# Moving the adapter low-part splits from the vector engine to GpSimd, with tile 0's weight splits and matmuls reordered

A Trainium2 kernel in raw Bass, reviewed for correctness before it was run.

## The reference

~~~python
import numpy as np
import jax
import jax.numpy as jnp
def _softmax(x, axis=-1):
    return jax.nn.softmax(x, axis=axis)
def _gelu(x):
    return jax.nn.gelu(x, approximate=True)
def _silu(x):
    return jax.nn.silu(x)
def _sigmoid(x):
    return jax.nn.sigmoid(x)
def _layernorm(x, axis=-1, eps=1e-05):
    m = jnp.mean(x, axis=axis, keepdims=True)
    v = jnp.var(x, axis=axis, keepdims=True)
    return (x - m) / jnp.sqrt(v + eps)
def _scatter_add(tgt, idx, src, axis=0):
    return tgt.at[idx].add(src)
def _segment_sum(src, seg, n):
    return jax.ops.segment_sum(src, seg, n)
kernel_name = 'mk_cond_resid_d2_seqx_r8_4ebedf'
def setup_inputs(seed: int=0):
    np.random.seed(seed)
    _w = jnp.asarray
    def _rec_inputs():
        import jax
        import jax.numpy as jnp
        _rk = jax.random.key(seed)
        x = 7.22e-05 + 1 * jax.random.normal(jax.random.fold_in(_rk, 1), (64, 32, 512), jnp.float32)
        _lenS = 32 - jax.random.randint(jax.random.fold_in(_rk, 7), (64,), 0, max(1, 32 // 4) + 1, jnp.int32)
        _lenS2 = 32 - jax.random.randint(jax.random.fold_in(_rk, 8), (64,), 0, max(1, 32 // 4) + 1, jnp.int32)
        itok_B_2_6 = jax.random.randint(jax.random.fold_in(_rk, 11), (64,), 2, 7, jnp.int32)
        itok_B_0_15 = jax.random.randint(jax.random.fold_in(_rk, 12), (64,), 0, 16, jnp.int32)
        return (x, itok_B_2_6, itok_B_0_15)
    x, itok_B_2_6, itok_B_0_15 = _rec_inputs()
    def _L0_cond_setup():
        import jax, jax.numpy as jnp
        import numpy as np
        B, N, H, F = (4, 64, 512, 1376)
        L, R, RANK = (1, 16, 16)
        SCALE = 0.5
        key = jax.random.key(seed)
        ks = jax.random.split(key, 12)
        nrm = lambda k, shape, fan: jax.random.normal(k, shape, jnp.float32) * fan ** (-0.5)
        inp = {'x': jax.random.normal(ks[0], (B, N, H), jnp.float32), 'W_gate': nrm(ks[1], (F, H), H), 'W_up': nrm(ks[2], (F, H), H), 'W_down': nrm(ks[3], (H, F), F), 'A_gate': nrm(ks[4], (L, R, RANK, H), H), 'B_gate': nrm(ks[5], (L, R, F, RANK), RANK), 'A_up': nrm(ks[6], (L, R, RANK, H), H), 'B_up': nrm(ks[7], (L, R, F, RANK), RANK), 'A_down': nrm(ks[8], (L, R, RANK, F), F), 'B_down': nrm(ks[9], (L, R, H, RANK), RANK), 'lora_indices': jax.random.randint(ks[10], (B,), 0, R), 'layer_idx': 0}
        return inp
    _L0_cond_all = _L0_cond_setup()
    _L0_cond_in = {k: v for k, v in _L0_cond_all.items() if k in ('W_gate', 'W_up', 'W_down', 'A_gate', 'B_gate', 'A_up', 'B_up', 'A_down', 'B_down')}
    del _L0_cond_all
    def _L1_cond_setup():
        import jax, jax.numpy as jnp
        import numpy as np
        B, C, T = (64, 32, 512)
        S, D = (16, 32)
        key = jax.random.key(seed)
        k1, k2, k3 = jax.random.split(key, 3)
        x = jax.random.normal(k1, (B, C, T), dtype=jnp.float32)
        condition = jax.random.randint(k2, (B,), 0, S, dtype=jnp.int64)
        bound = float(np.sqrt(6.0 / C))
        weights = jax.random.uniform(k3, (S, C, D), dtype=jnp.float32, minval=-bound, maxval=bound)
        return {'x': x, 'condition': condition, 'weights': weights}
    _L1_cond_all = _L1_cond_setup()
    _L1_cond_in = {k: v for k, v in _L1_cond_all.items() if k in ('weights',)}
    del _L1_cond_all
    return {'x': x, 'itok_B_2_6': itok_B_2_6, 'itok_B_0_15': itok_B_0_15, 'L0_cond_W_gate': _L0_cond_in['W_gate'], 'L0_cond_W_up': _L0_cond_in['W_up'], 'L0_cond_W_down': _L0_cond_in['W_down'], 'L0_cond_A_gate': _L0_cond_in['A_gate'], 'L0_cond_B_gate': _L0_cond_in['B_gate'], 'L0_cond_A_up': _L0_cond_in['A_up'], 'L0_cond_B_up': _L0_cond_in['B_up'], 'L0_cond_A_down': _L0_cond_in['A_down'], 'L0_cond_B_down': _L0_cond_in['B_down'], 'L1_cond_weights': _L1_cond_in['weights']}
def reference(x, itok_B_2_6, itok_B_0_15, L0_cond_W_gate, L0_cond_W_up, L0_cond_W_down, L0_cond_A_gate, L0_cond_B_gate, L0_cond_A_up, L0_cond_B_up, L0_cond_A_down, L0_cond_B_down, L1_cond_weights):
    import jax
    import jax.numpy as jnp
    def _L0_cond_ref(x, W_gate, W_up, W_down, A_gate, B_gate, A_up, B_up, A_down, B_down, lora_indices, layer_idx):
        import jax, jax.numpy as jnp
        import numpy as np
        B, N, H, F = (4, 64, 512, 1376)
        L, R, RANK = (1, 16, 16)
        SCALE = 0.5
        def lora_add(base, inp, A, B):
            Ab = A[layer_idx][lora_indices]
            Bb = B[layer_idx][lora_indices]
            t = jnp.einsum('bri,bni->bnr', Ab, inp)
            return base + jnp.einsum('bor,bnr->bno', Bb, t) * SCALE
        gate = lora_add(jnp.einsum('bnh,fh->bnf', x, W_gate), x, A_gate, B_gate)
        up = lora_add(jnp.einsum('bnh,fh->bnf', x, W_up), x, A_up, B_up)
        act = jax.nn.silu(gate) * up
        down = lora_add(jnp.einsum('bnf,hf->bnh', act, W_down), act, A_down, B_down)
        return down
    def _L1_cond_ref(x, condition, weights):
        import jax, jax.numpy as jnp
        import numpy as np
        B, C, T = (64, 32, 512)
        S, D = (16, 32)
        W = weights[condition]
        return jnp.einsum('bct,bcd->bdt', x, W)
    x = x + _L0_cond_ref(x, L0_cond_W_gate, L0_cond_W_up, L0_cond_W_down, L0_cond_A_gate, L0_cond_B_gate, L0_cond_A_up, L0_cond_B_up, L0_cond_A_down, L0_cond_B_down, itok_B_2_6, 0)
    x = x + _L1_cond_ref(x, itok_B_0_15, L1_cond_weights)
    return x
_drawn_inputs = setup_inputs
def setup_inputs(seed=0):
    import zlib
    import numpy as np
    out = dict(_drawn_inputs(seed))
    spreads = {}
    factors = {}
    for name, (base, spread) in spreads.items():
        noise = np.random.default_rng([zlib.crc32(name.encode()), seed]).standard_normal(out[name].shape)
        drawn = base * np.exp(spread * noise) if base else spread * noise
        out[name] = jnp.asarray(drawn.astype(out[name].dtype))
    for name, factor in factors.items():
        out[name] = (out[name] * factor).astype(out[name].dtype)
    return out
~~~

## The kernel before

This version passed the check below.

~~~python
from contextlib import ExitStack
import concourse.bass as bass
from concourse import mybir
F32 = mybir.dt.float32
F32R = mybir.dt.float32r
I32 = mybir.dt.int32
ALU = mybir.AluOpType
ACT = mybir.ActivationFunctionType
P = 128
SEQS, CH, H = 64, 32, 512
F = 1376
ADAPTERS, RANK = 16, 16
LORA_SCALE = 0.5
TILE_SEQS = P // CH
TILES = SEQS // TILE_SEQS
KH = H // P
RR = TILE_SEQS * RANK
SECTIONS = [(0, F - 1024), (F - 1024, 512), (F - 512, 512)]
NS = len(SECTIONS)
SECTION_CHUNKS = [[(c, min(P, c0 + n - c)) for c in range(c0, c0 + n, P)] for c0, n in SECTIONS]
CHUNKS = [c for chunks in SECTION_CHUNKS for c in chunks]
FIRST_CHUNK = [sum(map(len, SECTION_CHUNKS[:s])) for s in range(NS + 1)]
SHORT = next(i for i, (_, n) in enumerate(CHUNKS) if n < P)
NC = len(CHUNKS)
TC = 2 * RR
A_GU = KH * 2 * RANK
A_ROW = A_GU + NC * RANK
B_ROW = 2 * F + H
WD = H + RR
HALF = WD // 2
HALVES = [slice(0, HALF), slice(HALF, H)]
PIECE = 1024
SLOTS = 5
X_SLOT = 3
WARMING = 14
def weight_pieces():
    pieces = [(m, s, k) for s in range(NS) for m in ("gate", "up") for k in range(0, KH, 2)]
    c = 0
    while c < NC:
        n = 1 if c == SHORT or c + 1 in (SHORT, NC) else 2
        pieces.append(("down", c, n))
        c += n
    return pieces
PIECES = weight_pieces()
GU_PIECES = sum(m != "down" for m, _, _ in PIECES)
def pieces_to(m, s, k):
    return PIECES.index((m, s, k - k % 2)) + 1
def pieces_to_chunk(c):
    return next(i for i, (m, at, n) in enumerate(PIECES) if m == "down" and at <= c < at + n) + 1
def build(nc, x, xT, w_gate, w_up, w_down, a_rows, b_rows, mix_rows, which, mult, lane, out):
    with ExitStack() as ctx:
        def sb(name, shape, dt=F32):
            return ctx.enter_context(nc.sbuf_tensor(name, shape, dt))
        def bank(name):
            return ctx.enter_context(nc.psum_tensor(name, [P, 512], F32))
        def sem(name):
            return ctx.enter_context(nc.semaphore(name))
        w_cols = {"gate": KH * (F + TC), "up": KH * F}
        w_hi = {m: sb(f"w_{m}_hi", [P, w_cols[m]], F32R) for m in ("gate", "up")}
        w_lo = {m: sb(f"w_{m}_lo", [P, w_cols[m]], F32R) for m in ("gate", "up")}
        wd_hi = sb("wd_hi", [P, NC, WD], F32R)
        wd_lo = sb("wd_lo", [P, NC, WD], F32R)
        landing = sb("landing", [P, SLOTS, PIECE])
        a_raw = sb("a_raw", [P, TILE_SEQS, A_ROW])
        b_raw = sb("b_raw", [RR, B_ROW])
        b_gu = sb("b_gu", [P, 2 * F], F32R)
        b_dn = sb("b_dn", [P, H], F32R)
        xT_raw = sb("xT_raw", [P, KH * P])
        xT_hi = sb("xT_hi", [P, KH * P], F32R)
        xT_lo = sb("xT_lo", [P, KH * P], F32R)
        x_sb, out_sb = landing[:, X_SLOT, 0:H], landing[:, X_SLOT, H:2 * H]
        t_gu = sb("t_gu", [P, 2, 2 * RR])
        t_dn = sb("t_dn", [P, 2 * RR])
        tT_hi = sb("tT_hi", [P, 2, P], F32R)
        tT_lo = sb("tT_lo", [P, 2, P], F32R)
        tdT_hi = sb("tdT_hi", [P, P], F32R)
        tdT_lo = sb("tdT_lo", [P, P], F32R)
        act = [sb(f"act{i}", [P, 512]) for i in range(2)]
        actT_hi = sb("actT_hi", [P, NC, P], F32R)
        actT_lo = sb("actT_lo", [P, NC, P], F32R)
        mix_raw = sb("mix_raw", [P, CH])
        mix_w = sb("mix_w", [P, P])
        ident = sb("ident", [P, P])
        mask = sb("mask", [P, RR])
        which_sb = sb("which_sb", [P, TILES, TILE_SEQS + 2], I32)
        mult_sb = sb("mult_sb", [P, TILE_SEQS + 2], I32)
        lane_sb = sb("lane_sb", [P, TILE_SEQS + 2], I32)
        scaled = sb("scaled", [P, TILES, TILE_SEQS + 2], I32)
        rows = sb("rows", [P, TILES, TILE_SEQS + 2], I32)
        waited = sb("waited", [1, 1], I32)
        rows_now = sb("rows_now", [P, TILE_SEQS + 1], I32)
        mix_rows_now = sb("mix_rows_now", [P, 1], I32)
        ps_gate = [bank(f"ps_gate{i}") for i in range(2)]
        ps_up = [bank(f"ps_up{i}") for i in range(2)]
        ps_down = [bank(f"ps_down{i}") for i in range(2)]
        ps_turn = bank("ps_turn")
        ps_misc = bank("ps_misc")
        last_mix = [ps_misc, ps_up[1]]
        w_landed = [sem(f"w_landed{i}") for i in range(SLOTS)]
        which_landed = sem("which_landed")
        xT_landed = sem("xT_landed")
        x_landed = sem("x_landed")
        a_landed = sem("a_landed")
        b_landed = sem("b_landed")
        mix_landed = sem("mix_landed")
        stored = sem("stored")
        ident_zeroed = sem("ident_zeroed")
        ident_ready = sem("ident_ready")
        mask_zeroed = sem("mask_zeroed")
        mask_ready = sem("mask_ready")
        scaled_ready = sem("scaled_ready")
        rows_ready = sem("rows_ready")
        rows_copied = sem("rows_copied")
        mix_rows_copied = sem("mix_rows_copied")
        w_hi_ready = sem("w_hi_ready")
        xT_hi_ready = sem("xT_hi_ready")
        a_gu_hi_ready = sem("a_gu_hi_ready")
        b_gu_hi_ready = sem("b_gu_hi_ready")
        a_dn_hi_ready = sem("a_dn_hi_ready")
        b_dn_hi_ready = sem("b_dn_hi_ready")
        tT_hi_ready = sem("tT_hi_ready")
        tdT_hi_ready = sem("tdT_hi_ready")
        silu_ready = sem("silu_ready")
        actT_hi_ready = sem("actT_hi_ready")
        w_ready = sem("w_ready")
        xT_ready = sem("xT_ready")
        a_gu_ready = sem("a_gu_ready")
        b_gu_ready = sem("b_gu_ready")
        a_dn_ready = sem("a_dn_ready")
        b_dn_ready = sem("b_dn_ready")
        t_gu_ready = sem("t_gu_ready")
        tT_ready = sem("tT_ready")
        t_dn_ready = sem("t_dn_ready")
        tdT_ready = sem("tdT_ready")
        act_ready = sem("act_ready")
        actT_ready = sem("actT_ready")
        mix_ready = sem("mix_ready")
        h_ready = sem("h_ready")
        out_ready = sem("out_ready")
        t_done = sem("t_done")
        xT_used = sem("xT_used")
        section_done = sem("section_done")
        t_turned = sem("t_turned")
        td_turned = sem("td_turned")
        act_turned = sem("act_turned")
        down_done = sem("down_done")
        down_lora_done = sem("down_lora_done")
        mix_done = sem("mix_done")
        def w_at(w, m, s, k, ks=1, with_a=False):
            c0, n = SECTIONS[s]
            extra = TC if m == "gate" else 0
            step = n + (extra if s == 0 else 0)
            at = KH * (c0 + (extra if s else 0)) + k * step
            part = w[:, at:at + ks * step].rearrange("p (k c) -> p k c", c=step)
            return part if with_a else part[:, :, 0:n]
        def a_part(w):
            n = SECTIONS[0][1]
            return w_at(w, "gate", 0, 0, KH, with_a=True)[:, :, n:n + TC].rearrange("p k (q c) -> p q k c", q=TILE_SEQS)
        t_ps = slice(SECTIONS[0][1], SECTIONS[0][1] + TC)
        def b_section(b, s):
            c0, n = SECTIONS[s]
            return b.rearrange("p (g f) -> p g f", g=2)[:, :, c0:c0 + n]
        def slot_view(n):
            m, at, k = PIECES[n]
            slot = landing[:, n % SLOTS, :]
            if m == "down":
                rows_, cols = CHUNKS[at][1], k
                return (slot[0:rows_, 0:cols * H].rearrange("p (c n) -> p c n", n=H),
                        lambda part: {"hi": wd_hi, "lo": wd_lo}[part][0:rows_, at:at + cols, 0:H])
            return (slot[:, 0:2 * SECTIONS[at][1]].rearrange("p (k c) -> p k c", k=2),
                    lambda part: w_at({"hi": w_hi, "lo": w_lo}[part][m], m, at, k, 2))
        def turned(s):
            c, sizes = FIRST_CHUNK[s], [n for _, n in SECTION_CHUNKS[s]]
            whole = sizes.count(P)
            parts = [(P, c, whole, ps_turn[:, 0:whole * P].rearrange("p (c n) -> p c n", n=P))]
            if whole < len(sizes):
                parts.append((sizes[-1], c + whole, 1, ps_turn[0:sizes[-1], whole * P:(whole + 1) * P]
                              .rearrange("p (c n) -> p c n", n=P)))
            return parts
        block = ctx.enter_context(nc.Block())
        @block.sync
        def _(sp):
            def load_xT(t):
                sp.dma_start(xT_raw[:, :], xT[bass.ds(t * P, P), :]).then_inc(xT_landed, 16)
            def load_x(t):
                sp.dma_start(x_sb[:, :], x[bass.ds(t * P, P), :]).then_inc(x_landed, 16)
            def store(t):
                sp.wait_ge(out_ready, t + 1)
                sp.dma_start(out[bass.ds(t * P, P), :], out_sb[:, :]).then_inc(stored, 16)
            sp.dma_start(which_sb[:, :, :], which).then_inc(which_landed, 16)
            sp.dma_start(mult_sb[:, :], mult).then_inc(which_landed, 16)
            sp.dma_start(lane_sb[:, :], lane).then_inc(which_landed, 16)
            load_xT(0)
            for n, (m, at, k) in enumerate(PIECES):
                if n == GU_PIECES + 2:
                    sp.wait_ge(xT_ready, 1)
                    load_xT(1)
                if n >= SLOTS:
                    sp.wait_ge(w_ready, n - SLOTS + 1)
                raw, _ = slot_view(n)
                if m == "down":
                    f0, rows_ = CHUNKS[at]
                    src = w_down[f0:f0 + k * rows_, :].rearrange("(c p) n -> p c n", p=rows_)
                else:
                    c0, cols = SECTIONS[at]
                    src = {"gate": w_gate, "up": w_up}[m][:, KH * c0 + k * cols:KH * c0 + (k + 2) * cols]\
                        .rearrange("p (k c) -> p k c", k=2)
                sp.dma_start(raw, src).then_inc(w_landed[n % SLOTS], 16)
            sp.wait_ge(w_ready, max(n for n in range(len(PIECES)) if n % SLOTS == X_SLOT) + 1)
            load_x(0)
            with sp.Fori(2, TILES) as t:
                sp.wait_ge(xT_ready, t)
                load_xT(t)
                store(t - 2)
                load_x(t - 1)
            store(TILES - 2)
            load_x(TILES - 1)
            for half, cols in enumerate(HALVES):
                sp.wait_ge(out_ready, TILES + half)
                sp.dma_start(out[(TILES - 1) * P:TILES * P, cols], out_sb[:, cols]).then_inc(stored, 16)
            sp.wait_ge(stored, 16 * (TILES + 1))
        @block.gpsimd
        def _(pool):
            pool.memset(ident[:, :], 0.0).then_inc(ident_zeroed, 1)
            pool.wait_ge(ident_zeroed, 1)
            pool.affine_select(out=ident[:, :], in_=ident[:, :], compare_op=ALU.not_equal, fill=1.0, base=0,
                               pattern=[[-1, P]], channel_multiplier=1).then_inc(ident_ready, 1)
            pool.wait_ge(rows_ready, 1)
            def indirect_after(semaphore, value):
                pool.wait_ge(semaphore, value)
                pool.tensor_tensor(waited[:, :], lane_sb[0:1, 0:1], lane_sb[0:1, 0:1], ALU.add)
            def gathers(t, first=False):
                if not first:
                    pool.wait_ge(a_dn_ready, t)
                    pool.wait_ge(b_dn_ready, t)
                now = rows[:, bass.ds(t, 1), :].rearrange("p o c -> p (o c)")
                pool.tensor_copy(rows_now[:, :], now[:, 0:TILE_SEQS + 1])\
                    .then_inc(rows_copied, 1)
                indirect_after(rows_copied, t + 1)
                for q in range(TILE_SEQS):
                    pool.indirect_dma_start(
                        a_raw[:, q, :], None, a_rows,
                        bass.IndirectOffsetOnAxis(ap=rows_now[:, q:q + 1], axis=0)).then_inc(a_landed, 16)
                if not first:
                    pool.wait_ge(w_ready, len(PIECES) - 2)
                pool.indirect_dma_start(
                    b_raw[:, :], None, b_rows,
                    bass.IndirectOffsetOnAxis(ap=rows_now[0:RR, TILE_SEQS:TILE_SEQS + 1], axis=0))\
                    .then_inc(b_landed, 16)
                if not first:
                    pool.wait_ge(mix_ready, t)
                pool.tensor_copy(mix_rows_now[:, :], now[:, TILE_SEQS + 1:TILE_SEQS + 2]).then_inc(mix_rows_copied, 1)
                indirect_after(mix_rows_copied, t + 1)
                pool.indirect_dma_start(
                    mix_raw[:, :], None, mix_rows,
                    bass.IndirectOffsetOnAxis(ap=mix_rows_now[:, :], axis=0))\
                    .then_inc(mix_landed, 16)
            gathers(0, first=True)
            with pool.Fori(1, TILES) as t:
                gathers(t)
        @block.scalar
        def _(sc):
            def hi(dst, src):
                return nc.scalar.activation(dst, src, ACT.Copy)
            def split_x(t, first=False):
                sc.wait_ge(xT_landed, 16 * (t + 1))
                if not first:
                    sc.wait_ge(xT_used, t)
                hi(xT_hi[:, :], xT_raw[:, :]).then_inc(xT_hi_ready, 1)
            def split_a_gu(t, first=False):
                sc.wait_ge(a_landed, 16 * TILE_SEQS * (t + 1))
                if not first:
                    sc.wait_ge(t_done, t)
                hi(a_part(w_hi["gate"]), a_raw[:, :, 0:A_GU].rearrange("p q (k c) -> p q k c", k=KH)).then_inc(a_gu_hi_ready, 1)
            def split_b_section(s):
                sc.wait_ge(b_landed, 16)
                hi(b_section(b_gu[0:RR, :], s), b_section(b_raw[:, 0:2 * F], s)).then_inc(b_gu_hi_ready, 1)
            def split_b_gu(t):
                sc.wait_ge(b_landed, 16 * (t + 1))
                sc.wait_ge(section_done, NS * t)
                hi(b_gu[0:RR, :], b_raw[:, 0:2 * F]).then_inc(b_gu_hi_ready, 1)
            def split_weights(n0, n1):
                for n in range(n0, n1):
                    raw, to = slot_view(n)
                    sc.wait_ge(w_landed[n % SLOTS], 16 * (n // SLOTS + 1))
                    hi(to("hi"), raw).then_inc(w_hi_ready, 1)
            def turn_td(t):
                sc.wait_ge(td_turned, t + 1)
                hi(tdT_hi[:, :], ps_turn[:, 0:P]).then_inc(tdT_hi_ready, 1)
            def silu(t, s):
                n = SECTIONS[s][1]
                sc.wait_ge(section_done, NS * t + s + 1)
                if s == 2:
                    sc.wait_ge(act_turned, NS * t + 1)
                nc.scalar.activation(act[s % 2][:, 0:n], ps_gate[s % 2][:, 0:n], ACT.Silu).then_inc(silu_ready, 1)
            def act_hi(t, s):
                sc.wait_ge(act_turned, NS * t + s + 1)
                for rows_, c, cols, src in turned(s):
                    i = hi(actT_hi[0:rows_, c:c + cols, :], src)
                i.then_inc(actT_hi_ready, 1)
            def adapters_down(t, first):
                hi(wd_hi[:, :, H:WD].rearrange("p c (q r) -> p q c r", q=TILE_SEQS),
                   a_raw[:, :, A_GU:A_ROW].rearrange("p q (c r) -> p q c r", c=NC)).then_inc(a_dn_hi_ready, 1)
                if not first:
                    sc.wait_ge(down_lora_done, 2 * t)
                hi(b_dn[0:RR, :], b_raw[:, 2 * F:B_ROW]).then_inc(b_dn_hi_ready, 1)
            def turn_t(t):
                sc.wait_ge(t_turned, t + 1)
                hi(tT_hi[:, :, :], ps_turn[:, 0:2 * P].rearrange("p (g n) -> p g n", g=2)).then_inc(tT_hi_ready, 1)
            def tile_0():
                split_x(0, first=True)
                split_weights(0, 4)
                split_a_gu(0, first=True)
                split_weights(4, 6)
                turn_t(0)
                split_b_section(0)
                silu(0, 0)
                split_weights(6, 8)
                split_b_section(1)
                act_hi(0, 0)
                split_weights(8, 9)
                silu(0, 1)
                split_weights(9, 11)
                split_b_section(2)
                adapters_down(0, first=True)
                split_weights(11, 13)
                act_hi(0, 1)
                silu(0, 2)
                split_weights(13, 15)
                split_x(1)
                split_weights(15, 16)
                act_hi(0, 2)
                split_weights(16, len(PIECES))
                split_a_gu(1)
                split_b_gu(1)
            def tile(t, last=False):
                turn_td(t - 1)
                turn_t(t)
                adapters_down(t, first=False)
                silu(t, 0)
                act_hi(t, 0)
                silu(t, 1)
                act_hi(t, 1)
                if not last:
                    split_x(t + 1)
                silu(t, 2)
                act_hi(t, 2)
                if not last:
                    split_a_gu(t + 1)
                    split_b_gu(t + 1)
            sc.wait_ge(mask_ready, 1)
            nc.scalar.activation(act[0][0:1, 0:1], mask[0:1, 0:1], ACT.Silu)
            tile_0()
            with sc.Fori(1, TILES - 1) as t:
                tile(t)
            tile(TILES - 1, last=True)
            turn_td(TILES - 1)
        @block.vector
        def _(ve):
            def lo(dst, src, hi_part):
                return nc.vector.tensor_tensor(dst, src, hi_part.bitcast(F32), ALU.subtract)
            def split_x(t):
                ve.wait_ge(xT_hi_ready, t + 1)
                lo(xT_lo[:, :], xT_raw[:, :], xT_hi[:, :]).then_inc(xT_ready, 1)
            def split_a_gu(t):
                ve.wait_ge(a_gu_hi_ready, t + 1)
                lo(a_part(w_lo["gate"]), a_raw[:, :, 0:A_GU].rearrange("p q (k c) -> p q k c", k=KH),
                   a_part(w_hi["gate"])).then_inc(a_gu_ready, 1)
            def split_b_section(s):
                ve.wait_ge(b_gu_hi_ready, s + 1)
                lo(b_section(b_gu[RR:2 * RR, :], s), b_section(b_raw[:, 0:2 * F], s), b_section(b_gu[0:RR, :], s))\
                    .then_inc(b_gu_ready, 1)
            def split_b_gu(t):
                ve.wait_ge(b_gu_hi_ready, NS + t)
                lo(b_gu[RR:2 * RR, :], b_raw[:, 0:2 * F], b_gu[0:RR, :]).then_inc(b_gu_ready, 1)
            def split_weights(n0, n1):
                for n in range(n0, n1):
                    raw, to = slot_view(n)
                    ve.wait_ge(w_hi_ready, n + 1)
                    lo(to("lo"), raw, to("hi")).then_inc(w_ready, 1)
            def twice(ap, lead):
                o = ap.rearrange("p (o q r) -> p o q r", o=1, q=TILE_SEQS) if lead is None else lead
                return o.to_broadcast([P, 2, TILE_SEQS, RANK])
            mask2 = twice(mask[:, :], None)
            def mask_td(t):
                ve.wait_ge(down_done, t + 1)
                nc.vector.tensor_tensor(
                    t_dn[:, :].rearrange("p (o q r) -> p o q r", o=2, q=TILE_SEQS),
                    twice(ps_down[1][:, HALF - RR:HALF], None), mask2, ALU.mult).then_inc(t_dn_ready, 1)
            def mask_t(t):
                ve.wait_ge(t_done, t + 1)
                by_seq = ps_gate[0][:, t_ps].rearrange("p (o q g r) -> p o q g r", o=1, q=TILE_SEQS, g=2)
                for g in range(2):
                    last = nc.vector.tensor_tensor(
                        t_gu[:, g, :].rearrange("p (o q r) -> p o q r", o=2, q=TILE_SEQS),
                        twice(None, by_seq[:, :, :, g, :]), mask2, ALU.mult)
                last.then_inc(t_gu_ready, 1)
            def turn_td(t):
                ve.wait_ge(tdT_hi_ready, t + 1)
                lo(tdT_lo[:, :], ps_turn[:, 0:P], tdT_hi[:, :]).then_inc(tdT_ready, 1)
            def turn_t(t):
                ve.wait_ge(tT_hi_ready, t + 1)
                lo(tT_lo[:, :, :], ps_turn[:, 0:2 * P].rearrange("p (g n) -> p g n", g=2), tT_hi[:, :, :])\
                    .then_inc(tT_ready, 1)
            def spread_mix(t):
                ve.wait_ge(mix_landed, 16 * (t + 1))
                for q in range(TILE_SEQS):
                    r = slice(q * CH, (q + 1) * CH)
                    last = nc.vector.tensor_copy(mix_w[r, r], mix_raw[r, :])
                last.then_inc(mix_ready, 1)
            def residual_h(t):
                ve.wait_ge(x_landed, 16 * (t + 1))
                for half, cols in enumerate(HALVES):
                    ve.wait_ge(down_lora_done, 2 * t + half + 1)
                    nc.vector.tensor_tensor(x_sb[:, cols], x_sb[:, cols], ps_down[half][:, 0:cols.stop - cols.start],
                                            ALU.add).then_inc(h_ready, 1)
            def residual_out(t, first=False):
                ve.wait_ge(mix_done, 2 * (t + 1))
                if not first:
                    ve.wait_ge(stored, 16 * t)
                nc.vector.tensor_tensor(out_sb[:, :], x_sb[:, :], ps_misc[:, 0:H], ALU.add).then_inc(out_ready, 1)
            def gating(t, s):
                n = SECTIONS[s][1]
                ve.wait_ge(silu_ready, NS * t + s + 1)
                nc.vector.tensor_tensor(act[s % 2][:, 0:n], act[s % 2][:, 0:n], ps_up[s % 2][:, 0:n], ALU.mult)\
                    .then_inc(act_ready, 1)
            def act_lo(t, s):
                ve.wait_ge(actT_hi_ready, NS * t + s + 1)
                for rows_, c, cols, src in turned(s):
                    i = lo(actT_lo[0:rows_, c:c + cols, :], src, actT_hi[0:rows_, c:c + cols, :])
                i.then_inc(actT_ready, 1)
            def adapters_down(t):
                ve.wait_ge(a_dn_hi_ready, t + 1)
                lo(wd_lo[:, :, H:WD].rearrange("p c (q r) -> p q c r", q=TILE_SEQS),
                   a_raw[:, :, A_GU:A_ROW].rearrange("p q (c r) -> p q c r", c=NC),
                   wd_hi[:, :, H:WD].rearrange("p c (q r) -> p q c r", q=TILE_SEQS)).then_inc(a_dn_ready, 1)
                ve.wait_ge(b_dn_hi_ready, t + 1)
                lo(b_dn[RR:2 * RR, :], b_raw[:, 2 * F:B_ROW], b_dn[0:RR, :]).then_inc(b_dn_ready, 1)
            def tile_0():
                split_x(0)
                split_weights(0, 4)
                split_a_gu(0)
                split_weights(4, 5)
                mask_t(0)
                split_weights(5, 6)
                turn_t(0)
                split_b_section(0)
                gating(0, 0)
                split_weights(6, 8)
                split_b_section(1)
                act_lo(0, 0)
                split_weights(8, 9)
                gating(0, 1)
                split_weights(9, 11)
                split_b_section(2)
                adapters_down(0)
                split_weights(11, 13)
                act_lo(0, 1)
                gating(0, 2)
                split_weights(13, 15)
                split_x(1)
                split_weights(15, 16)
                act_lo(0, 2)
                split_weights(16, len(PIECES))
                split_a_gu(1)
            def tile(t, second=False, last=False):
                mask_td(t - 1)
                mask_t(t)
                turn_td(t - 1)
                turn_t(t)
                if second:
                    split_b_gu(t)
                spread_mix(t - 1)
                residual_h(t - 1)
                adapters_down(t)
                gating(t, 0)
                residual_out(t - 1, first=second)
                act_lo(t, 0)
                gating(t, 1)
                act_lo(t, 1)
                if not last:
                    split_x(t + 1)
                gating(t, 2)
                act_lo(t, 2)
                if not last:
                    split_a_gu(t + 1)
                    split_b_gu(t + 1)
            nc.vector.memset(mix_w[:, :], 0.0).then_inc(mask_zeroed, 1)
            nc.vector.memset(mask[:, :], 0.0).then_inc(mask_zeroed, 1)
            ve.wait_ge(mask_zeroed, 2)
            for q in range(TILE_SEQS):
                last = nc.vector.memset(mask[q * CH:(q + 1) * CH, q * RANK:(q + 1) * RANK], LORA_SCALE)
            last.then_inc(mask_ready, 1)
            ve.wait_ge(which_landed, 48)
            each = [P, TILES, TILE_SEQS + 2]
            nc.vector.tensor_tensor(scaled[:, :, :], which_sb[:, :, :],
                                    mult_sb[:, :].rearrange("p (o c) -> p o c", o=1).to_broadcast(each),
                                    ALU.mult).then_inc(scaled_ready, 1)
            ve.wait_ge(scaled_ready, 1)
            nc.vector.tensor_tensor(rows[:, :, :], scaled[:, :, :],
                                    lane_sb[:, :].rearrange("p (o c) -> p o c", o=1).to_broadcast(each),
                                    ALU.add).then_inc(rows_ready, 1)
            ve.wait_ge(mask_ready, 1)
            tile_0()
            tile(1, second=True)
            with ve.Fori(2, TILES - 1) as t:
                tile(t)
            tile(TILES - 1, last=True)
            mask_td(TILES - 1)
            turn_td(TILES - 1)
            spread_mix(TILES - 1)
            residual_h(TILES - 1)
            ve.wait_ge(stored, 16 * (TILES - 1))
            for half, cols in enumerate(HALVES):
                ve.wait_ge(mix_done, 2 * (TILES - 1) + half + 1)
                nc.vector.tensor_tensor(out_sb[:, cols], x_sb[:, cols],
                                        last_mix[half][:, 0:cols.stop - cols.start], ALU.add).then_inc(out_ready, 1)
        @block.tensor
        def _(pe):
            def base(ps, m, s, first=False, columns=None, ks=range(KH)):
                with_a = m == "gate" and s == 0
                cols = columns or slice(0, SECTIONS[s][1] + (TC if with_a and not first else 0))
                stops = not (first and with_a and not columns)
                for k in ks:
                    if first and not columns and k % 2 == 0:
                        pe.wait_ge(w_ready, pieces_to(m, s, k))
                    x_hi, x_lo = xT_hi[:, k * P:(k + 1) * P], xT_lo[:, k * P:(k + 1) * P]
                    hi, lo = (w_at(w[m], m, s, k, with_a=True)[:, 0, cols] for w in (w_hi, w_lo))
                    pe.matmul(ps[:, cols], x_hi, hi, start=(k == 0 and not columns), stop=False)
                    pe.matmul(ps[:, cols], x_hi, lo, start=False, stop=False)
                    last = pe.matmul(ps[:, cols], x_lo, hi, start=False, stop=stops and k == KH - 1)
                return last
            def lora(ps, g, s):
                c0, n = SECTIONS[s]
                b = b_gu[:, g * F + c0:g * F + c0 + n]
                pe.matmul(ps[:, 0:n], tT_hi[:, g, :], b, start=False, stop=False, skip_group_check=True)
                return pe.matmul(ps[:, 0:n], tT_lo[:, g, :], b, start=False, stop=True, skip_group_check=True)
            def turn_act(t, s):
                pe.wait_ge(act_ready, NS * t + s + 1)
                if s == 0:
                    pe.wait_ge(tT_ready, t + 1)
                else:
                    pe.wait_ge(actT_ready, NS * t + s)
                for i, (f0, n) in enumerate(SECTION_CHUNKS[s]):
                    at = f0 - SECTIONS[s][0]
                    last = pe.transpose(ps_turn[0:n, i * P:(i + 1) * P], act[s % 2][:, at:at + n], ident[:, :])
                last.then_inc(act_turned, 1)
            def down_chunks(t, s, first=False):
                pe.wait_ge(actT_ready, NS * t + s + 1)
                for c in range(FIRST_CHUNK[s], FIRST_CHUNK[s + 1]):
                    if first:
                        pe.wait_ge(w_ready, pieces_to_chunk(c))
                    k = CHUNKS[c][1]
                    for a, w in ((actT_hi, wd_hi), (actT_hi, wd_lo), (actT_lo, wd_hi)):
                        for half in range(2):
                            last = pe.matmul(ps_down[half][:, 0:HALF], a[0:k, c, :],
                                             w[0:k, c, half * HALF:(half + 1) * HALF],
                                             start=(c == 0 and a is actT_hi and w is wd_hi),
                                             stop=(c == NC - 1 and a is actT_lo))
                return last
            def turn_t(t):
                pe.wait_ge(t_gu_ready, t + 1)
                for g in range(2):
                    last = pe.transpose(ps_turn[:, g * P:(g + 1) * P], t_gu[:, g, :], ident[:, :])
                last.then_inc(t_turned, 1)
            def turn_td(t):
                pe.wait_ge(t_dn_ready, t + 1)
                pe.wait_ge(actT_ready, NS * (t + 1))
                pe.transpose(ps_turn[:, 0:P], t_dn[:, :], ident[:, :]).then_inc(td_turned, 1)
            def down_lora(t):
                pe.wait_ge(tdT_ready, t + 1)
                for half, cols in enumerate(HALVES):
                    for td in (tdT_hi, tdT_lo):
                        last = pe.matmul(ps_down[half][:, 0:cols.stop - cols.start], td[:, :], b_dn[:, cols],
                                         start=False, stop=(td is tdT_lo), skip_group_check=True)
                    last.then_inc(down_lora_done, 1)
            def mix(t, banks):
                pe.wait_ge(mix_ready, t + 1)
                for half, cols in enumerate(HALVES):
                    pe.wait_ge(h_ready, 2 * t + half + 1)
                    at = cols if banks[half] is ps_misc else slice(0, cols.stop - cols.start)
                    pe.matmul(banks[half][:, at], mix_w[:, :], x_sb[:, cols], start=True, stop=True)\
                      .then_inc(mix_done, 1)
            def tile(t, first=False):
                pe.wait_ge(xT_ready, t + 1)
                if first:
                    base(ps_gate[0], "gate", 0, first)
                    base(ps_up[0], "up", 0, first)
                    pe.wait_ge(a_gu_ready, 1)
                    base(ps_gate[0], "gate", 0, first, columns=t_ps).then_inc(t_done, 1)
                    base(ps_gate[1], "gate", 1, first, ks=range(0, KH // 2))
                    turn_t(t)
                    base(ps_gate[1], "gate", 1, first, ks=range(KH // 2, KH))
                    pe.wait_ge(b_gu_ready, 1)
                else:
                    pe.wait_ge(a_gu_ready, t + 1)
                    pe.wait_ge(act_ready, NS * t)
                    base(ps_gate[0], "gate", 0).then_inc(t_done, 1)
                    turn_td(t - 1)
                    base(ps_up[0], "up", 0)
                    pe.wait_ge(tdT_ready, t)
                    turn_t(t)
                    down_lora(t - 1)
                    base(ps_gate[1], "gate", 1)
                    pe.wait_ge(b_gu_ready, NS + t)
                pe.wait_ge(tT_ready, t + 1)
                lora(ps_gate[0], 0, 0)
                lora(ps_up[0], 1, 0).then_inc(section_done, 1)
                if not first:
                    mix(t - 1, [ps_misc, ps_misc])
                base(ps_up[1], "up", 1, first)
                turn_act(t, 0)
                if first:
                    pe.wait_ge(b_gu_ready, 2)
                lora(ps_gate[1], 0, 1)
                lora(ps_up[1], 1, 1).then_inc(section_done, 1)
                base(ps_gate[0], "gate", 2, first)
                base(ps_up[0], "up", 2, first).then_inc(xT_used, 1)
                turn_act(t, 1)
                if first:
                    pe.wait_ge(b_gu_ready, NS)
                lora(ps_gate[0], 0, 2)
                lora(ps_up[0], 1, 2).then_inc(section_done, 1)
                pe.wait_ge(a_dn_ready, t + 1)
                down_chunks(t, 0, first)
                turn_act(t, 2)
                down_chunks(t, 1, first)
                down_chunks(t, 2, first).then_inc(down_done, 1)
            pe.wait_ge(mask_zeroed, 1)
            for _ in range(WARMING):
                pe.matmul(ps_misc[:, 0:P], mix_w[:, :], mix_w[:, :], start=True, stop=True)
            pe.wait_ge(ident_ready, 1)
            tile(0, first=True)
            with pe.Fori(1, TILES) as t:
                tile(t)
            turn_td(TILES - 1)
            down_lora(TILES - 1)
            mix(TILES - 1, last_mix)
def kernel(x, itok_B_2_6, itok_B_0_15, L0_cond_W_gate, L0_cond_W_up, L0_cond_W_down, L0_cond_A_gate,
           L0_cond_B_gate, L0_cond_A_up, L0_cond_B_up, L0_cond_A_down, L0_cond_B_down, L1_cond_weights):
    import numpy as np
    import concourse.bacc as bacc
    from concourse.bass_utils import run_bass_kernel_spmd
    x = np.asarray(x)
    rows = x.reshape(SEQS * CH, H)
    def by_section(w):
        w = np.asarray(w).T.reshape(KH, P, F)
        return np.concatenate([w[:, :, c:c + n].transpose(1, 0, 2).reshape(P, KH * n) for c, n in SECTIONS], axis=1)
    def a_by_feature(a):
        return np.asarray(a)[0].reshape(ADAPTERS, RANK, KH, P).transpose(0, 3, 2, 1)
    a_down = np.asarray(L0_cond_A_down)[0]
    a_down_padded = np.zeros((ADAPTERS, RANK, NC, P), a_down.dtype)
    for c, (f0, n) in enumerate(CHUNKS):
        a_down_padded[:, :, c, :n] = a_down[:, :, f0:f0 + n]
    a_rows = np.concatenate([
        np.stack([a_by_feature(L0_cond_A_gate), a_by_feature(L0_cond_A_up)], axis=3).reshape(ADAPTERS * P, A_GU),
        a_down_padded.transpose(0, 3, 2, 1).reshape(ADAPTERS * P, NC * RANK),
    ], axis=1)
    b_rows = np.concatenate([
        np.asarray(b)[0].transpose(0, 2, 1).reshape(ADAPTERS * RANK, -1)
        for b in (L0_cond_B_gate, L0_cond_B_up, L0_cond_B_down)], axis=1)
    adapter = np.asarray(itok_B_2_6).astype(np.int32, copy=False).reshape(TILES, TILE_SEQS)
    cond = np.asarray(itok_B_0_15).astype(np.int32, copy=False).reshape(TILES, TILE_SEQS)
    which = np.concatenate([
        np.broadcast_to(adapter, (P, TILES, TILE_SEQS)),
        np.tile(adapter.repeat(RANK, axis=1).T, (P // RR, 1))[:, :, None],
        cond.repeat(CH, axis=1).T[:, :, None],
    ], axis=2)
    p = np.arange(P, dtype=np.int32)
    mult = np.tile(np.array([P] * TILE_SEQS + [RANK, CH], np.int32), (P, 1))
    lane = np.stack([p] * TILE_SEQS + [p % RANK, p % CH], axis=1)
    arrays = {
        "x": rows,
        "xT": rows.reshape(TILES, P, KH, P).transpose(0, 3, 2, 1).reshape(TILES * P, KH * P),
        "w_gate": by_section(L0_cond_W_gate),
        "w_up": by_section(L0_cond_W_up),
        "w_down": np.asarray(L0_cond_W_down).T,
        "a_rows": a_rows,
        "b_rows": b_rows,
        "mix_rows": np.asarray(L1_cond_weights).reshape(ADAPTERS * CH, CH),
        "which": which,
        "mult": mult,
        "lane": lane,
    }
    nc = bacc.Bacc("TRN2", target_bir_lowering=False, num_devices=1, dynamic_dma_scratch_size=4096)
    arrays = {f"in_{k}": np.ascontiguousarray(v) for k, v in arrays.items()}
    args = [nc.dram_tensor(k, v.shape, mybir.dt.from_np(v.dtype), kind="ExternalInput").ap()
            for k, v in arrays.items()]
    out = nc.dram_tensor("out", (SEQS * CH, H), F32, kind="ExternalOutput").ap()
    build(nc, *args, out)
    result = run_bass_kernel_spmd(nc, [arrays], core_ids=[0])
    return result.results[0]["out"].reshape(SEQS, CH, H)
~~~

## The change

The vector engine carries the low-part half of the hi/lo splitting, so the low-part subtractions for `b_gu`, the down-adapter columns of `wd_lo`, and `b_dn` move to GpSimd, which otherwise mostly issues gathers. GpSimd performs them after each tile's gathers. New waits on `a_gu_ready`, `b_gu_ready`, `a_dn_ready` and `b_dn_ready` replace the ordering that the vector program order used to supply. In tile 0 the scalar and vector engines split weight pieces about one step earlier, and the tensor engine fills its waits with halves of section 1's gate and up products.

~~~diff
--- before.py
+++ after.py
@@ -232,8 +232,9 @@
             def gathers(t, first=False):
                 if not first:
                     pool.wait_ge(a_dn_ready, t)
                     pool.wait_ge(b_dn_ready, t)
+                    pool.wait_ge(a_gu_ready, t)
                 now = rows[:, bass.ds(t, 1), :].rearrange("p o c -> p (o c)")
                 pool.tensor_copy(rows_now[:, :], now[:, 0:TILE_SEQS + 1])\
                     .then_inc(rows_copied, 1)
                 indirect_after(rows_copied, t + 1)
@@ -254,11 +255,34 @@
                 pool.indirect_dma_start(
                     mix_raw[:, :], None, mix_rows,
                     bass.IndirectOffsetOnAxis(ap=mix_rows_now[:, :], axis=0))\
                     .then_inc(mix_landed, 16)
+            def lo(dst, src, hi_part):
+                return nc.gpsimd.tensor_tensor(dst, src, hi_part.bitcast(F32), ALU.subtract)
+            def split_b_section(s):
+                pool.wait_ge(b_gu_hi_ready, s + 1)
+                lo(b_section(b_gu[RR:2 * RR, :], s), b_section(b_raw[:, 0:2 * F], s), b_section(b_gu[0:RR, :], s))\
+                    .then_inc(b_gu_ready, 1)
+            def split_b_gu(t):
+                pool.wait_ge(b_gu_hi_ready, NS + t)
+                lo(b_gu[RR:2 * RR, :], b_raw[:, 0:2 * F], b_gu[0:RR, :]).then_inc(b_gu_ready, 1)
+            def adapters_down(t):
+                pool.wait_ge(b_gu_ready, NS + t)
+                pool.wait_ge(a_dn_hi_ready, t + 1)
+                lo(wd_lo[:, :, H:WD].rearrange("p c (q r) -> p q c r", q=TILE_SEQS),
+                   a_raw[:, :, A_GU:A_ROW].rearrange("p q (c r) -> p q c r", c=NC),
+                   wd_hi[:, :, H:WD].rearrange("p c (q r) -> p q c r", q=TILE_SEQS)).then_inc(a_dn_ready, 1)
+                pool.wait_ge(a_dn_ready, t + 1)
+                pool.wait_ge(b_dn_hi_ready, t + 1)
+                lo(b_dn[RR:2 * RR, :], b_raw[:, 2 * F:B_ROW], b_dn[0:RR, :]).then_inc(b_dn_ready, 1)
             gathers(0, first=True)
+            for s in range(NS):
+                split_b_section(s)
+            adapters_down(0)
             with pool.Fori(1, TILES) as t:
                 gathers(t)
+                split_b_gu(t)
+                adapters_down(t)
         @block.scalar
         def _(sc):
             def hi(dst, src):
                 return nc.scalar.activation(dst, src, ACT.Copy)
@@ -308,30 +332,33 @@
                 sc.wait_ge(t_turned, t + 1)
                 hi(tT_hi[:, :, :], ps_turn[:, 0:2 * P].rearrange("p (g n) -> p g n", g=2)).then_inc(tT_hi_ready, 1)
             def tile_0():
                 split_x(0, first=True)
-                split_weights(0, 4)
+                split_weights(0, 5)
                 split_a_gu(0, first=True)
-                split_weights(4, 6)
+                split_weights(5, 7)
                 turn_t(0)
                 split_b_section(0)
+                split_weights(7, 8)
                 silu(0, 0)
-                split_weights(6, 8)
                 split_b_section(1)
+                split_weights(8, 9)
                 act_hi(0, 0)
-                split_weights(8, 9)
+                split_weights(9, 10)
                 silu(0, 1)
-                split_weights(9, 11)
+                split_weights(10, 11)
                 split_b_section(2)
+                split_weights(11, 12)
                 adapters_down(0, first=True)
-                split_weights(11, 13)
+                split_weights(12, 13)
                 act_hi(0, 1)
+                split_weights(13, 14)
                 silu(0, 2)
-                split_weights(13, 15)
+                split_weights(14, 16)
                 split_x(1)
-                split_weights(15, 16)
+                split_weights(16, 17)
                 act_hi(0, 2)
-                split_weights(16, len(PIECES))
+                split_weights(17, len(PIECES))
                 split_a_gu(1)
                 split_b_gu(1)
             def tile(t, last=False):
                 turn_td(t - 1)
@@ -365,15 +392,8 @@
             def split_a_gu(t):
                 ve.wait_ge(a_gu_hi_ready, t + 1)
                 lo(a_part(w_lo["gate"]), a_raw[:, :, 0:A_GU].rearrange("p q (k c) -> p q k c", k=KH),
                    a_part(w_hi["gate"])).then_inc(a_gu_ready, 1)
-            def split_b_section(s):
-                ve.wait_ge(b_gu_hi_ready, s + 1)
-                lo(b_section(b_gu[RR:2 * RR, :], s), b_section(b_raw[:, 0:2 * F], s), b_section(b_gu[0:RR, :], s))\
-                    .then_inc(b_gu_ready, 1)
-            def split_b_gu(t):
-                ve.wait_ge(b_gu_hi_ready, NS + t)
-                lo(b_gu[RR:2 * RR, :], b_raw[:, 0:2 * F], b_gu[0:RR, :]).then_inc(b_gu_ready, 1)
             def split_weights(n0, n1):
                 for n in range(n0, n1):
                     raw, to = slot_view(n)
                     ve.wait_ge(w_hi_ready, n + 1)
@@ -428,52 +448,39 @@
                 ve.wait_ge(actT_hi_ready, NS * t + s + 1)
                 for rows_, c, cols, src in turned(s):
                     i = lo(actT_lo[0:rows_, c:c + cols, :], src, actT_hi[0:rows_, c:c + cols, :])
                 i.then_inc(actT_ready, 1)
-            def adapters_down(t):
-                ve.wait_ge(a_dn_hi_ready, t + 1)
-                lo(wd_lo[:, :, H:WD].rearrange("p c (q r) -> p q c r", q=TILE_SEQS),
-                   a_raw[:, :, A_GU:A_ROW].rearrange("p q (c r) -> p q c r", c=NC),
-                   wd_hi[:, :, H:WD].rearrange("p c (q r) -> p q c r", q=TILE_SEQS)).then_inc(a_dn_ready, 1)
-                ve.wait_ge(b_dn_hi_ready, t + 1)
-                lo(b_dn[RR:2 * RR, :], b_raw[:, 2 * F:B_ROW], b_dn[0:RR, :]).then_inc(b_dn_ready, 1)
             def tile_0():
                 split_x(0)
-                split_weights(0, 4)
+                split_weights(0, 5)
                 split_a_gu(0)
-                split_weights(4, 5)
+                split_weights(5, 6)
                 mask_t(0)
-                split_weights(5, 6)
+                split_weights(6, 7)
                 turn_t(0)
-                split_b_section(0)
+                split_weights(7, 8)
                 gating(0, 0)
-                split_weights(6, 8)
-                split_b_section(1)
+                split_weights(8, 9)
                 act_lo(0, 0)
-                split_weights(8, 9)
+                split_weights(9, 10)
                 gating(0, 1)
-                split_weights(9, 11)
-                split_b_section(2)
-                adapters_down(0)
-                split_weights(11, 13)
+                split_weights(10, 13)
                 act_lo(0, 1)
+                split_weights(13, 14)
                 gating(0, 2)
-                split_weights(13, 15)
+                split_weights(14, 16)
                 split_x(1)
-                split_weights(15, 16)
+                split_weights(16, 17)
                 act_lo(0, 2)
-                split_weights(16, len(PIECES))
+                split_weights(17, len(PIECES))
                 split_a_gu(1)
             def tile(t, second=False, last=False):
                 mask_td(t - 1)
                 mask_t(t)
                 turn_td(t - 1)
                 turn_t(t)
-                if second:
-                    split_b_gu(t)
                 spread_mix(t - 1)
                 residual_h(t - 1)
-                adapters_down(t)
                 gating(t, 0)
                 residual_out(t - 1, first=second)
                 act_lo(t, 0)
                 gating(t, 1)
@@ -483,9 +490,8 @@
                 gating(t, 2)
                 act_lo(t, 2)
                 if not last:
                     split_a_gu(t + 1)
-                    split_b_gu(t + 1)
             nc.vector.memset(mix_w[:, :], 0.0).then_inc(mask_zeroed, 1)
             nc.vector.memset(mask[:, :], 0.0).then_inc(mask_zeroed, 1)
             ve.wait_ge(mask_zeroed, 2)
             for q in range(TILE_SEQS):
@@ -567,8 +573,9 @@
                 pe.wait_ge(t_dn_ready, t + 1)
                 pe.wait_ge(actT_ready, NS * (t + 1))
                 pe.transpose(ps_turn[:, 0:P], t_dn[:, :], ident[:, :]).then_inc(td_turned, 1)
             def down_lora(t):
+                pe.wait_ge(b_dn_ready, t + 1)
                 pe.wait_ge(tdT_ready, t + 1)
                 for half, cols in enumerate(HALVES):
                     for td in (tdT_hi, tdT_lo):
                         last = pe.matmul(ps_down[half][:, 0:cols.stop - cols.start], td[:, :], b_dn[:, cols],
@@ -585,13 +592,14 @@
                 pe.wait_ge(xT_ready, t + 1)
                 if first:
                     base(ps_gate[0], "gate", 0, first)
                     base(ps_up[0], "up", 0, first)
+                    base(ps_gate[1], "gate", 1, first, ks=range(0, KH // 2))
                     pe.wait_ge(a_gu_ready, 1)
                     base(ps_gate[0], "gate", 0, first, columns=t_ps).then_inc(t_done, 1)
-                    base(ps_gate[1], "gate", 1, first, ks=range(0, KH // 2))
+                    base(ps_gate[1], "gate", 1, first, ks=range(KH // 2, KH))
                     turn_t(t)
-                    base(ps_gate[1], "gate", 1, first, ks=range(KH // 2, KH))
+                    base(ps_up[1], "up", 1, first, ks=range(0, KH // 2))
                     pe.wait_ge(b_gu_ready, 1)
                 else:
                     pe.wait_ge(a_gu_ready, t + 1)
                     pe.wait_ge(act_ready, NS * t)
@@ -607,9 +615,9 @@
                 lora(ps_gate[0], 0, 0)
                 lora(ps_up[0], 1, 0).then_inc(section_done, 1)
                 if not first:
                     mix(t - 1, [ps_misc, ps_misc])
-                base(ps_up[1], "up", 1, first)
+                base(ps_up[1], "up", 1, first, ks=range(KH // 2 if first else 0, KH))
                 turn_act(t, 0)
                 if first:
                     pe.wait_ge(b_gu_ready, 2)
                 lora(ps_gate[1], 0, 1)
~~~

## The check

The check is the build for the chip, then a run in the instruction-level simulator with its race detector on. The run must end, and the outputs must be finite and agree with the reference within bounds. The ways it can end:

A. it passes
B. a data race: two accesses to the same memory (SBUF, PSUM or DRAM) that nothing orders, a PSUM bank conflict among them
C. a semaphore race: a wait that different increments can meet, or an increment or clear that is not ordered with a wait and can change what the wait sees
D. deadlock or hang: instructions wait on each other for ever, whether the build finds the cycle, the simulator stops, or the run times out
E. NaN or inf turns up in an output or on the way
F. wrong values: finite, but they differ from the reference by more than the check allows
G. a read of memory that was never written or still holds another tile's data, or an access out of bounds
H. the build refuses the kernel: no space, an operand or instruction that the hardware rules do not allow, or a check of the builder such as low-precision accumulation
I. the chip stops the program with an error

## The review, before the run

The greatest risk is ordering that the vector queue gave for free and that a Pool increment no longer gives.

**`a_raw` and `b_raw` reuse.**
- `gathers(t)` overwrites both buffers.
- The vector still reads `a_raw` in `split_a_gu(t-1)`; the new `pool.wait_ge(a_gu_ready, t)` covers that.
- Pool's reads for tile t-1 are closed by `pool.wait_ge(b_gu_ready, NS + t)` inside `adapters_down`, and by the `a_dn_ready` and `b_dn_ready` waits at the head of `gathers`.
- The scalar reads come before the `*_hi_ready` counts on which those splits wait.

**`b_gu`.**
- Scalar's `split_b_gu(t)` waits `section_done >= NS*t`, so tile t-1's `lora` is finished before either half is overwritten.
- Pool follows through `b_gu_hi_ready >= NS + t`.
- Scalar cannot overwrite the high half while Pool reads it, because `section_done` for that tile needs `lora`, which needs `b_gu_ready`.
- In tile 0, scalar splits sections 1 and 2 after `silu(0,0)` and `silu(0,1)`.

**`wd_lo` adapter columns.**
- Old reads end with `down_chunks(t-1)`. Scalar's `turn_td(t-1)` waits for `td_turned`, which follows them, and Pool waits for `a_dn_hi_ready`.
- In tile 0 Pool writes columns `H:WD` while the vector writes `0:H`. These are disjoint. The earlier version already had such interleaving unordered: `a_part` writes against gate reads.

**`b_dn`.**
- `down_lora` once relied on vector order and now has `pe.wait_ge(b_dn_ready, t + 1)`.
- Scalar's next write waits `down_lora_done >= 2*t`, which covers both PE and Pool reads.

**PSUM.**
- `a_dn_ready` used to tell PE that `residual_h(t-1)` had finished with `ps_down`. That is still known: `mix(t-1)` waits for both `h_ready` counts, and `turn_act(t,1)` waits for gating, which follows `residual_h`.
- `ps_up[1]`'s old reader is closed by `act_ready >= NS*t`.
- `ps_turn` keeps its `tT_ready`, `tdT_ready` and `actT_ready` waits.

**Counts.**
- `b_gu_ready` gets 3 + 15 = 18, and the last wait is NS + 15 = 18.
- `a_dn_ready` and `b_dn_ready` each get 16, and the final `down_lora(15)` asks for 16.
- Each of the three now has only Pool as incrementer.
- `a_gu_ready` reaches 16, and Pool asks for at most 15.

**Deadlock in the loop.**
- Pool blocks on `mix_ready >= t` before `split_b_gu(t)`.
- The vector reaches `spread_mix(t-1)` after `mask_td`, `mask_t`, `turn_td` and `turn_t`. None of these needs Pool beyond the a and b gathers, which are already issued.
- PE's `down_lora(t-1)` needs `b_dn_ready >= t`, met before `gathers(t)` proceeds.
- No cycle exists.

**Deadlock in tile 0.** There are 18 pieces in 5 slots.
- PE needs `w_ready` 5 for the first half of gate section 1. The vector splits pieces 0 to 4 before `split_a_gu(0)`.
- PE needs 6 before `turn_t`, and piece 5 precedes `mask_t`.
- PE needs 7 before the first lora, and piece 6 precedes the vector's `turn_t`.
- PE needs 8 before `turn_act(0,0)`, and piece 7 precedes gating.
- Pieces 8 and 9, then 10 and 11, become available before section 2's gate and up products. Pieces 12 to 17 follow for the down product.
- Pool's second b gather waits for `w_ready >= 16`, which does not depend on that gather.

**Accumulation.** The split `base` calls set start only at k = 0 and stop only at k = 3. The interleaved groups lie in other banks, so they do not clear one another's bits.

**Numerics and operands.**
- The subtraction and the F32R destination are the same as before.
- All Pool operands are in SBUF. The Trainium skill (PSUM — Partial Sum Buffer) bars GpSimd from PSUM, and none of the moved splits reads it.
- Pool-to-Pool reuse is separated by semaphore waits, as the Trainium skill (GPSIMD Engine Reference) requires.

**Least trusted place.** `lo(b_gu[RR:2 * RR, :], ...)` and its `b_dn` twin now run on Pool, reading partitions 0–63 and writing 64–127 as F32R. The same GPSIMD page says `tensor_tensor` cores work on their native 16 partitions, so a build rule could object to the shift or the dtype. No line shown forbids it, and the two inputs start together at partition 0.

A 76%, B 6%, C 3%, D 3%, E 1%, F 3%, G 1%, H 6%, I 1%.
Forecast: A.

## The result

The version passed the check.

## An earlier try

An earlier version of this change failed with a data race:

~~~text
RaceCondition: Serialization hazard (Pool instruction with Q7 core 0 writing SBUF partitions 64-79 then Pool instruction with Q7 core 4 writing SBUF partitions 64-79): the earlier instruction is Pool instruction #20 and engine Pool is only synchronized with Pool instructions through #19 when the current instruction issues; two Q7 cores both reading, or both writing, the same 16 SBUF partitions at the same time can corrupt data and hang the Pool engine (seen on trn2 hardware). Make the Pool engine wait for the earlier instruction's completion before it issues the current one.
Earlier instruction:
I-170 :  PL TensorTensor wait:S[b_gu_hi_ready]>=3 out=[dt.float32r@b_gu_set+176992:[[2752, 64], [1376, 2], [1, 512]]] in=[dt.float32@b_raw_set+864:[[3264, 64], [1376, 2], [1, 512]], dt.float32@b_gu_set+864:[[2752, 64], [1376, 2], [1, 512]]] op=AluOpType.subtract  update:S[b_gu_ready]++1
Current instruction:
[cut]
~~~

From that version to this one:

~~~diff
--- before.py
+++ after.py
@@ -266,10 +266,12 @@
                 pool.wait_ge(b_gu_hi_ready, NS + t)
                 lo(b_gu[RR:2 * RR, :], b_raw[:, 0:2 * F], b_gu[0:RR, :]).then_inc(b_gu_ready, 1)
             def adapters_down(t):
+                pool.wait_ge(b_gu_ready, NS + t)
                 pool.wait_ge(a_dn_hi_ready, t + 1)
                 lo(wd_lo[:, :, H:WD].rearrange("p c (q r) -> p q c r", q=TILE_SEQS),
                    a_raw[:, :, A_GU:A_ROW].rearrange("p q (c r) -> p q c r", c=NC),
                    wd_hi[:, :, H:WD].rearrange("p c (q r) -> p q c r", q=TILE_SEQS)).then_inc(a_dn_ready, 1)
+                pool.wait_ge(a_dn_ready, t + 1)
                 pool.wait_ge(b_dn_hi_ready, t + 1)
                 lo(b_dn[RR:2 * RR, :], b_raw[:, 2 * F:B_ROW], b_dn[0:RR, :]).then_inc(b_dn_ready, 1)
             gathers(0, first=True)
@@ -572,6 +574,7 @@
                 pe.wait_ge(actT_ready, NS * (t + 1))
                 pe.transpose(ps_turn[:, 0:P], t_dn[:, :], ident[:, :]).then_inc(td_turned, 1)
             def down_lora(t):
+                pe.wait_ge(b_dn_ready, t + 1)
                 pe.wait_ge(tdT_ready, t + 1)
                 for half, cols in enumerate(HALVES):
                     for td in (tdT_hi, tdT_lo):
~~~

## Which parts matter

Each of these was run through the same check:

- the change without its part at lines 236 to 236 (from `now = rows[:, bass.ds(t, 1), :].rearrange("p o c -> p (o c)")`) of the kernel before: passed the check
- the change without its part at lines 258 to 333 (from `gathers(0, first=True)`) of the kernel before: deadlocked ("DeadlockException: Deadlock detected! / simulate(): machine quiescent with 41 timeline(s) still parked — deadlock: /   core 0 I-172: parked on SemWait { wait: SyncWait { sync_type: semaphore, id: 134, ant_name: Some("a_dn_ready"), wait_mode: sem_ge_reg, wait_value: None, wait_reg: Some("Pool_Pool___fori_165_i_snap_168") }, receive_overhead_ns: 8 }")
- the change without its part at lines 369 to 464 (from `def split_b_section(s):`) of the kernel before: failed with a data race ("RaceCondition: Single-core race (core 0) / WRITE(b_gu) without proper synchronization with prior op WRITE(b_gu) which is DVE instruction #20, but this WRITE is only synchronized with DVE instructions through #18. / Prior Instruction I-430 : DVE TensorTensor wait:S[b_gu_hi_ready]>=1 out=[dt.float32r@b_gu_set+176128:[[2752, 64], [1376, 2], [1, 352]]] in=[dt.float32@b_raw_set:[[3264, 64], [1376, 2], [1, 352]], dt.float32@b_gu_set:[[2752, 64], [1376, 2], [1, 352]]] op=AluOpType.subtract  update:S[b_gu_ready]++1")

## Why

The version passed. The riskiest place is Pool work following Pool work in `adapters_down`, and the earlier try decides what holds it.

**`b_gu` low half, then `wd_lo`.**
- `lo(b_gu[RR:2 * RR, :], ...)` reads partitions 0–63 and writes 64–127. The race message has Q7 core 0 writing partitions 64–79 in that subtraction.
- The `wd_lo` split that follows spans all 128 partitions, and there core 4 writes 64–79.
- Pool's program order does not keep the two apart. The flagged pair is Pool instruction #20, whose wait `b_gu_hi_ready>=3` marks it as section 2, and a later instruction whose text is cut. Code order makes that the `wd_lo` split of `adapters_down(0)`.
- The message has Pool synchronized through #19. That fits the code: scalar's split of section 2 follows `silu(0, 1)`, which needs `section_done` 2, which PE raises only after `pe.wait_ge(b_gu_ready, 2)`. Only the third split was open.
- `pool.wait_ge(b_gu_ready, NS + t)` closes it: 3 increments by t = 0, and 3 + t after `split_b_gu(t)`. A count one lower would leave exactly the last split open.

**`wd_lo`, then `b_dn`, then the next tile.**
- The same shift occurs in reverse. Cores 4–7 write `wd_lo` on partitions 64–127, then cores 0–3 write `b_dn` there. `pool.wait_ge(a_dn_ready, t + 1)` separates them.
- The next Pool instruction writes all of `rows_now`. The old `pool.wait_ge(b_dn_ready, t)` now also separates that from the `b_dn` split.
- The three `split_b_section` calls need no wait between them, since each core reads and writes the same partitions in all three and their columns are disjoint.

**`b_dn` read by PE.**
- Before the change, `tdT_ready` came from the vector after its own `b_dn` split. Now the vector's program order no longer covers that split, which is Pool's.
- For t = 0 to 14 an order also exists through `gathers(t + 1)`: it waits `b_dn_ready`, and `a_landed`, `a_gu_hi_ready` and `a_gu_ready` lead from it to PE's next tile.
- `down_lora(15)` has no later gather, so there `pe.wait_ge(b_dn_ready, t + 1)`, asking for 16, is the link.

**`ps_down`.** `a_dn_ready` no longer implies `residual_h(t-1)`. The two `h_ready` waits in `mix(t - 1)` precede `down_chunks(t)` on PE and replace it.

**`a_raw`.** The run without `pool.wait_ge(a_gu_ready, t)` passed. The order exists anyway: `a_dn_ready` t needs scalar's `adapters_down(t-1)`, which follows `turn_t(t-1)`, which needs PE past its `a_gu_ready` wait.

**The move must be whole.**
- Lines 258 to 333 hold the Pool splits and scalar's tile 0 order. Without them no engine increments `a_dn_ready`. On its first trip, t = 1, Pool's loop asks for 1 and parks; no later line on any engine could supply it.
- Without lines 369 to 464 the vector still splits in tile 0, so `b_gu` has two writers of one half. The race names DVE instruction #20 as the prior one. The other writer is not printed; by the code it is Pool.

**Not settled.** The earlier try lacked three waits and stopped at the first. The second Pool wait and the PE wait were not left out separately (not run). Tile 0's PE reordering was not left out either (not run).

## On a chip

No chip run is shown. The race message says the two-core hazard was seen on trn2 hardware, and the Trainium skill (GPSIMD Engine Reference) says consecutive Pool instructions are no barrier between cores, so these waits matter there too. Whether GpSimd's subtraction into float32r gives the same bits on the chip, and whether the move saves time while VectorE and GpSimd share SBUF interfaces, nothing shown settles.

## The review in hindsight

The forecast was right. The deciding steps were the `b_dn` paragraph, which saw that vector order was lost and named the new PE wait, and "Pool-to-Pool reuse is separated by semaphore waits".

That second step was one line, and it was too thin for the place that had failed in the earlier try. The review named the shift from partitions 0–63 to 64–127 as least trusted, which is the right place, but feared "a build rule". It cited that cores work on native partitions and did not draw the consequence: core 0's results land where core 4 writes in the next instruction. It described `pool.wait_ge(b_gu_ready, NS + t)` as closing reads for the gathers, which is true, but did not name the job that the earlier try shows: separating two Pool writers. Listing each consecutive Pool pair with its partitions per core would have shown why both new waits in `adapters_down` are there.

It said that the `a_gu_ready` wait covers the vector's read of `a_raw`, which is true, but it did not see that other waits already order it; the run without that wait passed.

## What to carry to other kernels

When work moves to GpSimd, list each pair of Pool instructions with no completion wait between them, adjacent or not, and the partitions each core reads and writes. An instruction whose output starts at another partition than its input can make one core write partitions that another core writes in a later one; where it does, a semaphore wait or an explicit drain between them is needed. Also find every wait that relied on the old engine's program order, the last trip above all, and confirm that the old producer is gone and the new one is present, since runs with half of the move raced or deadlocked.
